# A change to a kernel

A Trainium2 kernel in raw Bass. Each change is traced through the code before it is run; then its result is given, and at the end why.

## The inputs

From the reference program:

~~~python
kernel_name = 'mk_xattn_ffn_d2_seqx_r8_b41c50'
~~~

The reference program's inputs, by name, type and shape:

~~~text
x: float32 [128, 64, 128]
ctx_1024: float32 [128, 64, 128]
L0_xattn_Wq: float32 [128, 128]
L0_xattn_Wk: float32 [128, 128]
L0_xattn_Wv: float32 [128, 128]
L0_xattn_gru_wih: float32 [384, 128]
L0_xattn_gru_whh: float32 [384, 128]
L0_xattn_gru_bih: float32 [384]
L0_xattn_gru_bhh: float32 [384]
L0_xattn_slot_norm_w: float32 [128]
L0_xattn_input_norm_w: float32 [128]
L0_ffn_router_w: float32 [8, 128]
L0_ffn_rg: float32 [8, 128, 512]
L0_ffn_ru: float32 [8, 128, 512]
L0_ffn_rd: float32 [8, 512, 128]
L0_ffn_sg: float32 [128, 1024]
L0_ffn_su: float32 [128, 1024]
L0_ffn_sd: float32 [1024, 128]
L1_xattn_igate_kernel: float32 [384, 8]
L1_xattn_igate_bias: float32 [8]
L1_xattn_fgate_kernel: float32 [384, 8]
L1_xattn_fgate_bias: float32 [8]
L1_ffn_gate_w: float32 [8, 128]
L1_ffn_expert_bias: float32 [8]
L1_ffn_w_up: float32 [8, 176, 128]
L1_ffn_w_down: float32 [8, 128, 176]
L1_ffn_shared_w_up: float32 [176, 128]
L1_ffn_shared_w_down: float32 [128, 176]
~~~

## The kernel

This version passes the check below. Parts that the changes do not touch are left out, as marked.

~~~python
from contextlib import ExitStack
import concourse.bass as bass
from concourse import mybir
ALU = mybir.AluOpType
ACT = mybir.ActivationFunctionType
AX = mybir.AxisListType
F32 = mybir.dt.float32
BF16 = mybir.dt.bfloat16
I32 = mybir.dt.int32
P = 128
BATCH, SLOTS, D = 128, 64, 128
TOKENS = BATCH * SLOTS
TILES = TOKENS // P
CT = 4
CHUNKS = TILES // CT
PAIRS = CHUNKS // 2
ITERS = 3
STEPS = 2 * ITERS
W = CT * P
NE = 8
FILLS = 20
# ... lines 22 to 31 left out
def program(nc, ins, out, stop_after=None):
    with ExitStack() as ctx:
        phase = [ctx]
        def sb(name, shape, dt=F32):
            return phase[-1].enter_context(nc.sbuf_tensor(name, shape, dt))
        def psum(name):
            return ctx.enter_context(nc.psum_tensor(name, [P, 512], F32))
# ... lines 39 to 42 left out
        def lasting_sem(name):
            return ctx.enter_context(nc.semaphore(name))
# ... lines 45 to 53 left out
        identity = sb("identity", [P, P])
# ... lines 55 to 62 left out
        slot_w = sb("slot_w", [P, 1]); input_w = sb("input_w", [P, 1])
        key_fold = sb("key_fold", [P, P])
        value_fold = sb("value_fold", [P, 3 * P])
        router_wT = sb("router_wT", [P, NE])
        x1R = sb("x1R", [P, TILES, D])
        logitR = sb("logitR", [P, TILES, NE])
# ... lines 69 to 77 left out
        phase.append(ctx.enter_context(ExitStack()))
# ... lines 79 to 81 left out
        phase.append(ctx.enter_context(ExitStack()))
# ... lines 83 to 86 left out
        xin = two("xin", [P, CT, D]); xres = two("xres", [P, CT, D]); pin = two("pin", [P, CT, D])
        PT = two("PT", [P, W]); kT = four("kT", [P, W]); vw = four("vw", [P, CT, 3 * P])
# ... lines 89 to 96 left out
        slots_tm = two("slots_tm", [P, CT, D]); x2s = two("x2s", [P, CT, D]); x2Ts = two("x2Ts", [P, W])
# ... lines 98 to 102 left out
        bank_t = [psum("bank_t0"), psum("bank_t1")]
# ... lines 104 to 109 left out
        s_vv = sem("pre_variances"); s_rr = sem("pre_rstd"); s_pn = sem("ctx_normed"); s_xn = sem("x_normed")
        s_fill = sem("transit_filled"); s_drain = sem("transit_drained")
        s_sq = sem("h_squared")
        s_ss = sem("square_sums"); s_rd = sem("slot_rstd_spread"); s_rsb = sem("slot_rstd_copied"); s_cd = sem("column_recip_spread"); s_cb = sem("column_recip_broadcast"); s_s = sem("scores_multiplied"); s_ssv = sem("square_sums_eps"); s_rs = sem("slot_rstd")
        s_sc = sem("scores_scaled"); s_mx = sem("score_max"); s_sub = sem("scores_shifted"); s_e = sem("score_exp")
        s_sum = sem("exp_sums"); s_rec = sem("exp_sum_recip"); s_a = sem("attn_ready")
        s_cs = sem("column_sums"); s_ce = sem("column_sums_eps"); s_cr = sem("column_sums_recip"); s_a2 = sem("attn_normed")
# ... lines 117 to 119 left out
        s_zd = sem("z_times_n"); s_h = sem("h_updated")
        s_x1 = sem("x1_ready"); s_tst = sem("x1_stats"); s_tmv = sem("x1_mean_var"); s_tv = sem("x1_var_eps")
        s_tr2 = sem("x1_rstd"); s_x2 = sem("x2_ready"); s_rv = sem("router_rms_input"); s_rva = sem("router_rms_square")
        s_rx = sem("router_rms"); s_x1c = sem("x1_copied"); s_x2c = sem("x2_copied"); s_x2tc = sem("x2_turned_copied")
# ... lines 124 to 128 left out
        def wait(eng, semaphore, value):
            if not (isinstance(value, int) and value <= 0):
                eng.wait_ge(semaphore, value)
        def number(step):
            i, _, it, b = step
            return STEPS * i + 2 * it + b + 1
        def following(step, steps, last):
            i, p, it, b = step
            at = 2 * it + b + steps
# ... lines 138 to 150 stand in the diff
            with eng.Fori(0, PAIRS // 2 - 1) as u:
                body(2 * u + 1, 1, False, False)
                body(2 * u + 2, 0, False, False)
            body(PAIRS - 1, 1, False, True)
            epilogue()
        def stored_w(sp):
            loads = [(wq[:], ins["L0_xattn_Wq"]), (wk[:], ins["L0_xattn_Wk"]), (wv[:], ins["L0_xattn_Wv"]),
                     (wihT[:], ins["wihT"]), (whhT[:], ins["whhT"]),
                     (gru_b[:, 0:3], ins["bihT"]), (gru_b[:, 3:6], ins["bhhT"]),
                     (slot_w[:], ins["L0_xattn_slot_norm_w"].rearrange("(p o) -> p o", o=1)),
                     (input_w[:], ins["L0_xattn_input_norm_w"].rearrange("(p o) -> p o", o=1)),
                     (router_wT[:], ins["routerT"])]
            for dst, src in loads:
                sp.dma_start(dst, src).then_inc(s_w, 16)
            return 16 * len(loads)
        W_A = 160
        with nc.Block() as block:
            @block.sync
            def _(sp):
                assert stored_w(sp) == W_A
                for b in range(2):
                    sp.dma_start(pin[b][:], ctx_d[b]).then_inc(s_p[b], 16)
                    sp.dma_start(xin[b][:], x_d[b]).then_inc(s_x[b], 16)
# ... lines 174 to 176 left out
                for k in range(NE * CAP // 1024):
                    sp.dma_start(dispatched[1024 * k:1024 * k + 1024].rearrange("(p r) d -> p (r d)", p=P),
                                 zeros).then_inc(s_zero, 16)
# ... lines 180 to 188 stand in the diff
                        sp.wait_ge(s_x1, 2 * i + b - 1)
                        sp.dma_start(xres[b][:], x_d[2 * i + b]).then_inc(s_xr[b], 16)
                load(1)
                with sp.Fori(2, PAIRS) as i:
                    load(i)
                    load_residual(i - 1)
                load_residual(PAIRS - 1)
            @block.gpsimd
            def _(pool):
                nc.gpsimd.memset(zeros, 0.0).then_inc(s_zeros, 1)
                nc.gpsimd.memset(identity[:], 1.0).then_inc(s_memset, 1)
# ... lines 200 to 202 left out
                nc.gpsimd.affine_select(out=identity[:], in_=identity[:], compare_op=ALU.is_equal, fill=0.0, base=0,
                                        pattern=[[-1, P]], channel_multiplier=1).then_inc(s_id, 1)
                pool.wait_ge(s_const, 6)
                for k, semaphore in enumerate((s_x1c, s_x2c, s_x2tc)):
                    nc.gpsimd.memset(credit[:, k:k + 1], 0.0).then_inc(semaphore, 2)
                def slot_rstd(step):
                    n, b = number(step), step[3]
                    pool.wait_ge(s_ssv, n)
                    nc.gpsimd.tensor_tensor(rs[b][:], ssv[b][:], minus_half[:, 0:CT], ALU.pow).then_inc(s_rs, 1)
                def input_rstd(i, b):
# ... lines 213 to 216 left out
                    nc.gpsimd.tensor_tensor(pin[b][:], pin[b][:],
                                            rr[b][:, 0:CT].unsqueeze(2).to_broadcast([P, CT, D]),
                                            ALU.mult).then_inc(s_pn, 1)
                def x1_rstd(i, b):
# ... lines 221 to 224 left out
                    nc.gpsimd.tensor_copy(x1R[:, bass.ds((2 * i + b) * CT, CT), :], slots_tm[b][:]).then_inc(s_x1c, 1)
                def x2_kept(i, b):
                    g = 2 * i + b + 1
                    pool.wait_ge(s_rv, g)
                    nc.gpsimd.tensor_tensor(routeR[:, bass.ds((2 * i + b) * CT, CT)], rv[b][:], minus_half[:, 0:CT],
                                            ALU.pow).then_inc(s_rx, 1)
# ... lines 231 to 237 stand in the diff
                    for b in range(2):
                        input_rstd(0, b)
                    for b in range(2):
                        slot_rstd((0, 0, 0, b))
                def body(i, p, first, last):
                    for at in range(STEPS):
# ... lines 244 to 248 left out
                        if first:
                            continue
                        if at in (0, 1):
# ... lines 252 to 259 stand in the diff
                        x1_rstd(PAIRS - 1, b)
                    for b in range(2):
                        x2_kept(PAIRS - 1, b)
                        x2_turned_kept(PAIRS - 1, b)
                pairs_in_turn(pool, prologue, body, epilogue)
            @block.scalar
            def _(act):
                act.wait_ge(s_fold, 2)
                nc.scalar.activation(key_fold[:], bank_t[0][:, 0:P], ACT.Identity, scale=input_w[:, 0:1]).then_inc(s_folded, 1)
                nc.scalar.activation(value_fold[:], bank_t[1][:, 0:3 * P], ACT.Identity,
                                     scale=input_w[:, 0:1]).then_inc(s_folded, 1)
                act.wait_ge(s_folded, 2)
                nc.scalar.activation(gate_bias[:, 3:4], gru_b[:, 2:3], ACT.Identity).then_inc(s_drain, 1)
                nc.scalar.activation(gate_bias[:, 2:3], gru_b[:, 5:6], ACT.Identity, scale=0.5).then_inc(s_drain, 1)
                nc.scalar.activation(act_scratch[:, 0:1], gru_b[:, 0:1], ACT.Identity).then_inc(s_tr, 1)
                nc.scalar.activation(act_scratch[:, 1:2], gru_b[:, 0:1], ACT.Identity).then_inc(s_hnb, 1)
# ... lines 276 to 307 stand in the diff
                def hidden_part(step):
                    act.wait_ge(s_hn, number(step))
                    nc.scalar.activation(hnb[step[3]][:], bank_hn[:], ACT.Identity, bias=gate_bias[:, 2:3],
                                         scale=0.5).then_inc(s_hnb, 1)
                def exponentials(step):
# ... lines 313 to 323 stand in the diff
                    exponentials((0, 0, 0, 0))
                def body(i, p, first, last):
                    for at in range(STEPS):
                        step = (i, p, at // 2, at % 2)
                        n = number(step)
                        other, again = following(step, 1, last), following(step, 2, last)
                        act.wait_ge(s_gr, n)
                        nc.scalar.activation(rgate[:], bank_r[:], ACT.Tanh, bias=gate_bias[:, 0:1],
                                             scale=0.5).then_inc(s_tr, 1)
                        act.wait_ge(s_t2, n + 1)
                        nc.scalar.activation(ngate[:], t1[:], ACT.Tanh, bias=gate_bias[:, 3:4]).then_inc(s_n, 1)
                        act.wait_ge(s_gz, n)
                        nc.scalar.activation(zgate[:], bank_z[:], ACT.Tanh, bias=gate_bias[:, 1:2],
# ... lines 337 to 368 stand in the diff
                nc.vector.memset(batch_ones[:], 0.0).then_inc(s_cleared, 1)
                v.wait_ge(s_cleared, 1)
                nc.vector.memset(batch_ones[0:64, 0:64], 1.0).then_inc(s_const, 1)
                nc.vector.memset(batch_ones[64:128, 64:128], 1.0).then_inc(s_const, 1)
                v.wait_ge(s_id, 1)
                nc.vector.tensor_copy(fold_eye[0:64, :], identity[0:64, 0:64]).then_inc(s_const, 1)
                nc.vector.tensor_copy(fold_eye[64:128, :], identity[64:128, 64:128]).then_inc(s_const, 1)
# ... lines 376 to 385 left out
                def input_stats(i, b):
                    g = 2 * i + b + 1
                    v.wait_ge(s_x[b], 16 * i + 16)
                    for j in range(CT):
                        nc.vector.bn_stats(stats[b][:, CT + j, :], xin[b][:, j, :])
                    v.wait_ge(s_p[b], 16 * i + 16)
                    for j in range(CT):
                        last = nc.vector.bn_stats(stats[b][:, j, :], pin[b][:, j, :])
                    last.then_inc(s_xst, 1)
                    v.wait_ge(s_xst, g)
                    nc.vector.memset(carrier[:], 0.0)
                    for j in range(2 * CT):
                        last = nc.vector.bn_aggr(mv[b][:, j, :], stats[b][:, j, :])
                    last.then_inc(s_xmv, 1)
                    v.wait_ge(s_xmv, g)
                    nc.vector.tensor_tensor(vv[b][:, 0:CT], mv[b][:, 0:CT, 0], mv[b][:, 0:CT, 0], ALU.mult).then_inc(s_pss, 1)
                    v.wait_ge(s_pss, 2 * g - 1)
                    nc.vector.scalar_tensor_tensor(vv[b][:, 0:CT], vv[b][:, 0:CT], RMS_EPS, mv[b][:, 0:CT, 1], ALU.add,
                                                   ALU.add).then_inc(s_pss, 1)
                    v.wait_ge(s_pss, 2 * g)
                    nc.vector.tensor_scalar(vv[b][:, CT:2 * CT], mv[b][:, CT:2 * CT, 1], LN_EPS, None, ALU.add).then_inc(s_vv, 1)
                def input_normed(i, b):
                    g = 2 * i + b + 1
                    v.wait_ge(s_rr, g)
                    for j in range(CT):
                        last = nc.vector.tensor_scalar(xin[b][:, j, :], xin[b][:, j, :], mv[b][:, CT + j, 0:1],
                                                       rr[b][:, CT + j:CT + j + 1], ALU.subtract, ALU.mult)
                    last.then_inc(s_xn, 1)
                def square_sums(step):
                    n, b = number(step), step[3]
                    v.wait_ge(s_ss, n)
                    nc.vector.tensor_scalar(ssv[b][:], bank_s[b][:, 256:256 + CT], 4.0 * D * RMS_EPS, None,
                                            ALU.add).then_inc(s_ssv, 1)
                def slot_rstd_spread(step):
                    n, b = number(step), step[3]
                    v.wait_ge(s_rs, n)
                    nc.vector.tensor_tensor(rs_diag[b][:], fold_eye[:].unsqueeze(1).to_broadcast([P, CT, 64]),
                                            rs[b][:].unsqueeze(2).to_broadcast([P, CT, 64]),
                                            ALU.mult).then_inc(s_rd, 1)
                def shift_scores(step):
                    n, b = number(step), step[3]
# ... lines 427 to 437 left out
                def softmax(step):
                    n, b = number(step), step[3]
# ... lines 440 to 449 left out
                def column_recip(step):
                    n, b = number(step), step[3]
# ... lines 452 to 459 left out
                def context_norm(step):
                    n, b = number(step), step[3]
# ... lines 462 to 467 left out
                def candidate(step):
                    n, b = number(step), step[3]
                    v.wait_ge(s_tr, n + 1)
                    v.wait_ge(s_hnb, n + 1)
                    nc.vector.scalar_tensor_tensor(t1[:], rgate[:], 1.0, hnb[b][:], ALU.add,
                                                   ALU.mult).then_inc(s_t1, 1)
# ... lines 474 to 485 stand in the diff
                    v.wait_ge(s_kp, n)
                    v.wait_ge(s_zd, n)
                    nc.vector.scalar_tensor_tensor(h[b][p][:], kept[:], 0.5, ngate[:], ALU.mult,
# ... lines 489 to 495 stand in the diff
                    for j in range(CT):
                        last = nc.vector.bn_stats(tstats[b][:, j, :], slots_tm[b][:, j, :])
                    last.then_inc(s_tst, 1)
# ... lines 499 to 505 left out
                def x2_normed(i, b):
                    g = 2 * i + b + 1
                    v.wait_ge(s_tr2, g)
                    v.wait_ge(s_x2c, g)
                    for j in range(CT):
                        last = nc.vector.tensor_scalar(x2s[b][:, j, :], slots_tm[b][:, j, :],
                                                       tmv[b][:, j, 0:1], tr[b][:, j:j + 1], ALU.subtract, ALU.mult)
                    last.then_inc(s_x2, 1)
                    nc.vector.tensor_tensor(rv[b][:], tr[b][:], tr[b][:], ALU.mult).then_inc(s_rva, 1)
                    v.wait_ge(s_rva, 2 * g - 1)
                    nc.vector.tensor_tensor(rv[b][:], rv[b][:], tmv[b][:, :, 1], ALU.mult).then_inc(s_rva, 1)
                    v.wait_ge(s_rva, 2 * g)
                    nc.vector.tensor_scalar(rv[b][:], rv[b][:], F32_EPS, None, ALU.add).then_inc(s_rv, 1)
                def prologue():
                    for b in range(2):
                        input_stats(0, b)
                    for b in range(2):
                        input_normed(0, b)
                    for b in range(2):
                        square_sums((0, 0, 0, b))
                    for b in range(2):
                        slot_rstd_spread((0, 0, 0, b))
# ... lines 528 to 530 left out
                    column_recip(begin)
                    context_norm(begin)
                def body(i, p, first, last):
                    for at in range(STEPS):
# ... lines 535 to 563 stand in the diff
                    for b in range(2):
                        x2_normed(PAIRS - 1, b)
                pairs_in_turn(v, prologue, body, epilogue)
            @block.tensor
            def _(pe):
                pe.wait_ge(s_w, W_A)
                pe.wait_ge(s_const, 6)
                pe.wait_ge(s_id, 1)
                nc.tensor.matmul(bank_t[0][:, 0:P], wk[:], wq[:], start=True, stop=True).then_inc(s_fold, 1)
# ... lines 573 to 612 stand in the diff
                    pe.wait_ge(s_sq, n)
                    for j in range(CT):
                        last = nc.tensor.matmul(bank_s[b][:, 256 + j:257 + j], hsq[b][:, j * P:(j + 1) * P], ones1[:],
                                                start=True, stop=True)
                    last.then_inc(s_ss, 1)
                def slot_scores(step):
                    i, p, it, b = step
                    n = number(step)
# ... lines 621 to 623 left out
                    for j in range(CT):
                        for q in range(2):
                            at = j * P + 64 * q
                            last = nc.tensor.matmul(bank_s[b][half(q), 256 + 64 * j:320 + 64 * j],
                                                    kT[b][p][:, at:at + 64], h[b][p][:, at:at + 64], start=True, stop=True)
                    last.then_inc(s_s, 1)
                def hidden_gate(step, gate):
                    i, p, it, b = step
                    bank, weight, read = ((bank_r, 0, s_tr), (bank_z, 1, s_tz), (bank_hn, 2, s_hnb))[gate]
                    pe.wait_ge(read, number(step))
                    last = nc.tensor.matmul(bank[:], whhT[:, weight * P:(weight + 1) * P], h[b][p][:], start=True,
                                            stop=(gate == 2), skip_group_check=True)
                    if gate == 2:
                        last.then_inc(s_hn, 1)
                def column_sums(step):
                    n, b = number(step), step[3]
                    pe.wait_ge(s_a, n)
                    for j in range(CT):
                        last = nc.tensor.matmul(bank_s[b][:, j:j + 1], attn[b][:, j, :], ones1[:], start=True, stop=True)
                    last.then_inc(s_cs, 1)
                def column_spread(step):
                    n, b = number(step), step[3]
                    pe.wait_ge(s_cd, n)
                    nc.tensor.matmul(bank_s[b][:, 0:256], batch_ones[:], cs_diag[b][:].rearrange("p j k -> p (j k)"),
                                     start=True, stop=True).then_inc(s_cb, 1)
                def input_gate(step, gate):
                    i, p, it, b = step
                    n = number(step)
                    bank, done = ((bank_r, s_gr), (bank_z, s_gz), (bank_xn, s_gx))[gate]
                    if gate == 0:
                        pe.wait_ge(s_a2, n)
                    if gate == 2:
                        pe.wait_ge(s_t2, n)
                    for j in range(CT):
                        last = nc.tensor.matmul(bank[:, j * P:(j + 1) * P], vw[b][p][:, j, gate * P:(gate + 1) * P],
                                                attn[b][:, j, :], start=(gate == 2), stop=True,
# ... lines 660 to 670 stand in the diff
                    for gate in (0, 2, 1):
                        hidden_gate(begin, gate)
                    slot_scores(begin)
                    column_sums(begin)
                    column_spread(begin)
                def body(i, p, first, last):
                    for at in range(STEPS):
                        step = (i, p, at // 2, at % 2)
                        other, again = following(step, 1, last), following(step, 2, last)
                        input_gate(step, 0)
                        input_gate(step, 2)
# ... lines 682 to 717 stand in the diff
        ranks = sb("ranks", [P, TILES, NE])
        before = sb("before", [P, P], BF16)
        ones_bf = sb("ones_bf", [P, P], BF16)
# ... lines 721 to 739 left out
        with nc.Block() as block:
# ... lines 741 to 746 left out
            def _(pool):
# ... lines 748 to 750 left out
                nc.gpsimd.affine_select(out=before[:], in_=before[:], compare_op=ALU.is_gt, fill=0.0, base=0,
# ... lines 752 to 754 left out
                for t in range(TILES):
                    for k in range(2):
                        nc.gpsimd.indirect_dma_start(
                            out=dispatched, out_offset=bass.IndirectOffsetOnAxis(ap=scatterR[:, k, t:t + 1], axis=0),
# ... lines 759 to 761 left out
            def _(act):
                act.wait_ge(s_ratio, 1)
                nc.scalar.activation(ratio[:], ratio[:], ACT.Exp).then_inc(s_exp, 1)
                with act.Fori(0, PAIRS) as i:
# ... lines 766 to 770 left out
            def _(v):
# ... lines 772 to 783 left out
                done(nc.vector.tensor_tensor(logit[:], logitR[:], spread(routeR[:]), ALU.mult))
# ... lines 785 to 795 left out
                totals = bank_t[1][:].rearrange("p (t e) -> p t e", e=NE)
# ... lines 797 to 832 left out
            def _(pe):
# ... lines 834 to 837 left out
                nc.tensor.matmul(bank_t[1][:], ones_bf[:], flat, start=True, stop=True).then_inc(s_rank, 1)
# ... lines 839 to 883 left out
        with nc.Block() as block:
# ... lines 885 to 912 left out
            def _(act):
                nc.scalar.activation(act_scratch[:, 0:1], gru_b[:, 0:1], ACT.Identity).then_inc(s_xgc, 1)
                nc.scalar.activation(act_scratch[:, 1:2], gru_b[:, 0:1], ACT.Identity).then_inc(s_xgc, 1)
                with act.Fori(0, NE // 2) as i:
                    for r in range(KG):
                        n = KG * i + r + 1
                        act.wait_ge(s_xgt, n)
                        nc.scalar.activation(xgT[r % 2][:], bank_t[r % 2][:, 0:GROUP], ACT.Identity).then_inc(s_xgc, 1)
# ... lines 921 to 1014 left out
        with nc.Block() as block:
# ... lines 1016 to 1054 left out
            def _(pool):
# ... lines 1056 to 1071 left out
                def gather(i, b):
# ... lines 1073 to 1075 left out
                    nc.gpsimd.tensor_copy(idx[b][:], gatherR[:, :, bass.ds(c * CT, CT)]).then_inc(D_["idx"], 1)
                    pool.wait_ge(D_["idx"], c + 1)
                    settle(pool, d_pool)
                    for j in range(CT):
                        for k in range(2):
                            nc.gpsimd.indirect_dma_start(
                                out=gb[b][:, j, k, :], out_offset=None, in_=expert_out,
                                in_offset=bass.IndirectOffsetOnAxis(ap=idx[b][:, k, j:j + 1], axis=0)).then_inc(d_gat[b], 16)
                def values(i, b):
                    c = 2 * i + b
                    pool.wait_ge(d_ct[b], 16 * i + 16)
                    wait(pool, D_["U"], c - 1)
                    settle(pool, d_pool)
                    for j in range(CT):
                        last = nc.gpsimd.tensor_copy(vaug[b][:, j, :, 0:HD],
                                                     ct[b][:, j, :].rearrange("p (h e) -> p h e", h=NH))
                    last.then_inc(D_["vcopy"], 1)
# ... lines 1093 to 1103 left out
            def _(act):
                nc.scalar.preload_act_table_set("natural_log_exp_and_others")
                act.wait_ge(D_["const"], 5)
                def rstd(i, b):
# ... lines 1108 to 1111 left out
                    nc.scalar.activation(drs[b][:], dln[b][:], ACT.Exp, scale=-0.5).then_inc(D_["rstd"], 1)
                def turned(i, b):
                    c = 2 * i + b
                    act.wait_ge(D_["ctT"], c + 1)
                    nc.scalar.activation(ckT[b][:], turn_bank[0][:], ACT.Identity).then_inc(D_["kTc"], 1)
                    act.wait_ge(D_["qT"], c + 1)
                    nc.scalar.activation(qT[b][:], turn_bank[1][:], ACT.Identity).then_inc(D_["qTc"], 1)
# ... lines 1119 to 1122 left out
                def gate_logs(i, b):
# ... lines 1124 to 1127 left out
                    nc.scalar.activation(fa[b][:], fa[b][:], ACT.Exp, scale=-1.0).then_inc(D_["exp"], 1)
                    act.wait_ge(D_["exp"], c + 1)
                    nc.scalar.activation(fa[b][:], fa[b][:], ACT.Ln, bias=1.0).then_inc(D_["ln1"], 1)
                def columns(i, b):
                    c = 2 * i + b
                    act.wait_ge(D_["rowsB"], c + 1)
                    nc.scalar.activation(gtm[b][:], small_bank[:, 0:TH], ACT.Identity).then_inc(D_["gtm"], 1)
                    nc.scalar.activation(enorm[b][:], small_bank[:, TH:2 * TH], ACT.Exp, scale=-1.0).then_inc(D_["en"], 1)
# ... lines 1136 to 1140 left out
                def body(i, b, more):
# ... lines 1142 to 1162 left out
                    nc.scalar.activation(fac[:], fac[:], ACT.Exp, scale=-0.5).then_inc(D_["f"], 1)
# ... lines 1164 to 1296 left out
            def _(pe):
                pe.wait_ge(D_["wsum"], 1)
                pe.wait_ge(D_["ones_v"], 3)
                def turn(i, b, part):
                    c = 2 * i + b
                    if part == 0:
                        pe.wait_ge(d_ct[b], 16 * i + 16)
                        wait(pe, D_["kTc"], c)
                        src, done = ct[b], "ctT"
                    else:
                        pe.wait_ge(D_["qn"], c + 1)
                        wait(pe, D_["qm"], c)
                        src, done = qn[b], "qT"
# ... lines 1310 to 1322 left out
                def rows_of_gates(i, b):
# ... lines 1324 to 1326 left out
                    nc.tensor.transpose(small_bank[0:TH, P:2 * P], ig[b][:].rearrange("p j e -> p (j e)"),
                                        identity[:]).then_inc(D_["rowsT"], 1)
                def columns(i, b):
# ... lines 1330 to 1333 left out
                    nc.tensor.transpose(small_bank[:, TH:2 * TH], cmrow[b][:].rearrange("p q t -> p (q t)"),
                                        identity[0:TH, 0:TH]).then_inc(D_["rowsB"], 1)
# ... lines 1336 to 1341 left out
                def body(i, b, more):
# ... lines 1343 to 1349 left out
                    def values(j):
                        for hh in range(NH):
                            for q in range(2):
                                at = ((j % 2) * NH + hh) * (HD + 1)
                                last = nc.tensor.matmul(u_bank[j // 2][half(q), at:at + HD + 1], cmat[half(q), j, hh, :],
                                                        vaug[b][half(q), j, hh, :], start=True, stop=True)
                        if j == CT - 1:
                            last.then_inc(D_["U"], 1)
# ... lines 1358 to 1427 left out
        with nc.Block() as block:
            @block.sync
            def _(sp):
# ... lines 1431 to 1454 left out
                for b in range(2):
                    sp.wait_ge(e_store[b], 16 * PAIRS)
            @block.gpsimd
            def _(pool):
# ... lines 1459 to 1463 left out
                for part in range(3):
                    pool.wait_ge(E_["const"], part + 1)
# ... lines 1466 to 1474 left out
                def lay_parts(c):
                    wait(pool, E_["partsT"], c)
                    settle(pool, e_pool)
                    nc.gpsimd.tensor_copy(parts[:], partsR[:, bass.ds(c * CT, CT), :]).then_inc(E_["laid"], 1)
# ... lines 1479 to 1483 left out
            def _(act):
# ... lines 1485 to 1488 left out
                nc.scalar.activation(ers[:], eln[:], ACT.Exp, scale=-0.5).then_inc(E_["rstd"], 1)
                def turned(i, b):
                    c = 2 * i + b
                    act.wait_ge(E_["turn"], c + 1)
                    wait(act, E_["gate"], c - 1)
                    wait(act, E_["kept"], c - 1)
                    nc.scalar.activation(xeT[b][:], turn_bank[b][:], ACT.Identity).then_inc(E_["turned"], 1)
                def exponentials(i, b, more):
# ... lines 1497 to 1499 left out
                    act.wait_ge(E_["gate"], c + 1)
                    nc.scalar.activation(sc[:, bass.ds(c * CT, CT), :].rearrange("p j e -> p (j e)"),
                                         gate_out[b][:, 0:CT * NE], ACT.Exp, scale=-1.0).then_inc(E_["exp"], 1)
                chunks_in_turn(act, lambda: turned(0, 0), exponentials)
                def scores_turned(c):
                    act.wait_ge(E_["partsT"], c + 1)
                    nc.scalar.activation(scT[:], small_bf[0:3 * NE, 0:W], ACT.Identity).then_inc(E_["scoresT"], 1)
# ... lines 1507 to 1520 left out
            def _(v):
# ... lines 1522 to 1524 left out
                nc.vector.tensor_copy(ident_bf[:], identity[:]).then_inc(E_["cast"], 1)
# ... lines 1526 to 1584 left out
                def output(c, b, rounds):
                    v.wait_ge(E_["down"], c + 1)
                    wait(v, e_store[b], 16 * rounds)
                    nc.vector.tensor_tensor(yout[b][:], sum_bank[b][:].rearrange("p (j d) -> p j d", d=D),
                                            x1R[:, bass.ds(c * CT, CT), :], ALU.add).then_inc(E_["out"], 1)
# ... lines 1590 to 1608 left out
            def _(pe):
# ... lines 1610 to 1617 left out
                def gates(i, b, more):
# ... lines 1619 to 1626 left out
                    last.then_inc(E_["gate"], 1)
# ... lines 1628 to 1666 left out
                def body(i, b, more):
                    c = 2 * i + b
                    def up(k):
                        wait(pe, E_["relu"], KA * c + k - 1)
                        bank = hid_bank[k % 2]
# ... lines 1672 to 1720 left out
    for name, value in laid.items():
# ... lines 1722 to 1728 left out
~~~

## The check

Each version is built for the chip and then run in the instruction-level simulator with its race detector on. The run must end, and the outputs must be finite and agree with the reference within bounds. A version can fail by a data race, a semaphore race, a deadlock, NaN or inf, wrong values, a read of memory that it has not written, or a refusal by the build. The simulator fills memory that was never written with NaN and refuses most reads of bytes that still belong to an earlier tile.

## Change 1, to the kernel above

~~~diff
--- before.py
+++ after.py
@@ -138,13 +138,33 @@
             if at < STEPS:
                 return (i, p, at // 2, at % 2)
             return None if last else (i + 1, 1 - p, 0, at - STEPS)
-        T_SLOTS, T_X2, T_X, T_CTX, T_KEY, T_VALUE = (0, 1), (2, 4), (6, 13), (7, 14), (8, 15), (9, 16)
-        FIRST_FILLS = FILLS - T_X[0]
-        def fill_number(i, q):
+        PLAN = ([("slots", 0)], [("slots", 1)],
+                [("x", 0), ("ctx", 0)], [("key", 0)],
+                [("x2", 0), ("value", 0, 0)], [("logits", 0), ("value", 0, 1)],
+                [("x2", 1), ("value", 0, 2)], [("logits", 1), ("value", 0, 3)],
+                [("x", 1), ("ctx", 1)], [("key", 1)],
+                [("value", 1, 0), ("value", 1, 1)], [("value", 1, 2), ("value", 1, 3)])
+        PLACES = [what for part in PLAN for what in part]
+        assert len(PLACES) == FILLS
+        def prepares(what):
+            return what[0] in ("x", "ctx", "key", "value")
+        PREPARING = [what for what in PLACES if prepares(what)]
+        FINISHING = [what for what in PLACES if not prepares(what)]
+        def fill_number(i, *what):
             if isinstance(i, int) and i < 0:
-                return q - T_X[0]
-            missing = FIRST_FILLS if isinstance(i, int) and i == PAIRS else 0
-            return FILLS * i + q + FIRST_FILLS - T_X[0] - missing
+                return PREPARING.index(what)
+            if isinstance(i, int) and i == 0:
+                return len(PREPARING) + PREPARING.index(what)
+            if isinstance(i, int) and i == PAIRS:
+                return 2 * len(PREPARING) + FILLS * (i - 2) + len(FINISHING) + FINISHING.index(what)
+            if isinstance(i, int) and i == PAIRS - 1:
+                return 2 * len(PREPARING) + FILLS * (i - 1) + FINISHING.index(what)
+            return FILLS * i + 2 * len(PREPARING) - FILLS + PLACES.index(what)
+        def transit_bank(i, *what):
+            at = fill_number(i, *what) if isinstance(i, int) else PLACES.index(what)
+            return bank_t[at % 2]
+        def planned(part, first, last):
+            return [what for what in PLAN[part] if (prepares(what) and not last) or (not prepares(what) and not first)]
         def pairs_in_turn(eng, prologue, body, epilogue):
             prologue()
             body(0, 0, True, False)
@@ -180,9 +200,9 @@
                 sp.wait_ge(s_zero, 16 * (NE * CAP // 1024))
                 def load(i):
                     for b in range(2):
-                        sp.wait_ge(s_fill, fill_number(i - 2, T_X[b]) + 1)
+                        sp.wait_ge(s_fill, fill_number(i - 2, "x", b) + 1)
                         sp.dma_start(xin[b][:], x_d[2 * i + b]).then_inc(s_x[b], 16)
-                        sp.wait_ge(s_fill, fill_number(i - 2, T_CTX[b]) + 1)
+                        sp.wait_ge(s_fill, fill_number(i - 2, "ctx", b) + 1)
                         sp.dma_start(pin[b][:], ctx_d[2 * i + b]).then_inc(s_p[b], 16)
                 def load_residual(i):
                     for b in range(2):
@@ -231,7 +251,7 @@
                     pool.wait_ge(s_x2, g)
                     nc.gpsimd.tensor_copy(x2R[:, bass.ds((2 * i + b) * CT, CT), :], x2s[b][:]).then_inc(s_x2c, 1)
                 def x2_turned_kept(i, b):
-                    pool.wait_ge(s_drain, fill_number(i + 1, T_X2[b]) + 3)
+                    pool.wait_ge(s_drain, fill_number(i + 1, "x2", b) + 3)
                     nc.gpsimd.tensor_copy(x2TR[:, bass.ds(2 * i + b, 1), :].rearrange("p o w -> p (o w)"),
                                           x2Ts[b][:]).then_inc(s_x2tc, 1)
                 def prologue():
@@ -252,8 +272,8 @@
                             x1_rstd(i - 1, at)
                         if at in (1, 2):
                             x2_kept(i - 1, at - 1)
-                        if at in (2, 3):
-                            x2_turned_kept(i - 1, at - 2)
+                        if at in (3, 4):
+                            x2_turned_kept(i - 1, at - 3)
                 def epilogue():
                     pool.wait_ge(s_zero, 16 * (NE * CAP // 1024))
                     for b in range(2):
@@ -276,32 +296,35 @@
                 nc.scalar.activation(act_scratch[:, 2:3], gru_b[:, 0:1], ACT.Identity).then_inc(s_tz, 1)
                 act.wait_ge(s_bias, 3)
                 act.wait_ge(s_drain, 2)
-                def drain(i, q, out_ap, in_ap, **kw):
-                    act.wait_ge(s_fill, fill_number(i, q) + 1)
-                    return nc.scalar.activation(out_ap, in_ap, ACT.Identity, **kw).then_inc(s_drain, 1)
-                def drain_x(i, p, b):
-                    drain(i, T_X[b], h[b][1 - p][:], bank_t[T_X[b] % 2][:], scale=2.0)
-                def drain_ctx(i, b):
-                    drain(i, T_CTX[b], PT[b][:], bank_t[T_CTX[b] % 2][:])
-                def drain_keys(i, p, b):
-                    drain(i, T_KEY[b], kT[b][1 - p][:], bank_t[T_KEY[b] % 2][:], scale=slot_w[:, 0:1])
-                def drain_values(i, p, b):
-                    for j in range(CT):
-                        q = T_VALUE[b] + j
-                        drain(i, q, vw[b][1 - p][:, j, :], bank_t[q % 2][:, 0:3 * P])
-                def drain_slots(i, b):
-                    act.wait_ge(s_x1c, 2 * i + b - 1)
-                    drain(i, T_SLOTS[b], slots_tm[b][:].rearrange("p j d -> p (j d)"), bank_t[T_SLOTS[b] % 2][:], scale=0.5)
-                def drain_x2(i, b):
+                def drain(i, p, what):
+                    name, b = what[0], what[1]
                     c = 2 * i - 2 + b
-                    act.wait_ge(s_x2tc, c + 1)
-                    drain(i, T_X2[b], x2Ts[b][:], bank_t[T_X2[b] % 2][:])
-                    drain(i, T_X2[b] + 1, logitR[:, bass.ds(c * CT, CT), :].rearrange("p j e -> p (j e)"),
-                          bank_t[(T_X2[b] + 1) % 2][:, 0:CT * NE])
+                    if name == "slots":
+                        act.wait_ge(s_x1c, c + 1)
+                    if name == "x2":
+                        act.wait_ge(s_x2tc, c + 1)
+                    act.wait_ge(s_fill, fill_number(i, *what) + 1)
+                    bank = transit_bank(i, *what)
+                    if name == "slots":
+                        out_ap, in_ap, scale = slots_tm[b][:].rearrange("p j d -> p (j d)"), bank[:], 0.5
+                    elif name == "x2":
+                        out_ap, in_ap, scale = x2Ts[b][:], bank[:], 1.0
+                    elif name == "logits":
+                        out_ap = logitR[:, bass.ds(c * CT, CT), :].rearrange("p j e -> p (j e)")
+                        in_ap, scale = bank[:, 0:CT * NE], 1.0
+                    elif name == "x":
+                        out_ap, in_ap, scale = h[b][1 - p][:], bank[:], 2.0
+                    elif name == "ctx":
+                        out_ap, in_ap, scale = PT[b][:], bank[:], 1.0
+                    elif name == "key":
+                        out_ap, in_ap, scale = kT[b][1 - p][:], bank[:], slot_w[:, 0:1]
+                    else:
+                        out_ap, in_ap, scale = vw[b][1 - p][:, what[2], :], bank[:, 0:3 * P], 1.0
+                    nc.scalar.activation(out_ap, in_ap, ACT.Identity, scale=scale).then_inc(s_drain, 1)
                 def squared(step, initial=None):
                     i, p, it, b = step
                     if it == 0:
-                        act.wait_ge(s_drain, fill_number(i - 1, T_X[b]) + 3)
+                        act.wait_ge(s_drain, fill_number(i - 1, "x", b) + 3)
                     else:
                         act.wait_ge(s_h, number(step) - 2)
                     nc.scalar.activation(hsq[b][:], h[b][p][:], ACT.Square).then_inc(s_sq, 1)
@@ -313,11 +336,8 @@
                     act.wait_ge(s_sub, number(step))
                     nc.scalar.activation(score[step[3]][:], score[step[3]][:], ACT.Exp).then_inc(s_e, 1)
                 def prologue():
-                    for b in range(2):
-                        drain_x(-1, 1, b)
-                        drain_ctx(-1, b)
-                        drain_keys(-1, 1, b)
-                        drain_values(-1, 1, b)
+                    for what in PREPARING:
+                        drain(-1, 1, what)
                     for b in range(2):
                         squared((0, 0, 0, b))
                     hidden_part((0, 0, 0, 0))
@@ -337,32 +357,17 @@
                                              scale=0.5).then_inc(s_tz, 1)
                         if other:
                             exponentials(other)
-                        if at in (0, 1) and not first:
-                            drain_slots(i, at)
-                        if at in (2, 3) and not first:
-                            drain_x2(i, at - 2)
-                        if at == 3 and not last:
-                            drain_x(i, p, 0)
-                            drain_ctx(i, 0)
-                        if at == 4 and not last:
-                            drain_values(i, p, 0)
-                            drain_x(i, p, 1)
-                        if at == 5 and not last:
-                            drain_ctx(i, 1)
+                        for what in planned(2 * at, first, last):
+                            drain(i, p, what)
                         if again:
                             squared(again)
                         if other:
                             hidden_part(other)
-                        if at == 3 and not last:
-                            drain_keys(i, p, 0)
-                        if at == 5 and not last:
-                            drain_keys(i, p, 1)
-                            drain_values(i, p, 1)
+                        for what in planned(2 * at + 1, first, last):
+                            drain(i, p, what)
                 def epilogue():
-                    for b in range(2):
-                        drain_slots(PAIRS, b)
-                    for b in range(2):
-                        drain_x2(PAIRS, b)
+                    for what in FINISHING:
+                        drain(PAIRS, 0, what)
                 pairs_in_turn(act, prologue, body, epilogue)
             @block.vector
             def _(v):
@@ -474,12 +479,15 @@
                     v.wait_ge(s_t1, n)
                     v.wait_ge(s_gx, n)
                     nc.vector.tensor_tensor(t1[:], bank_xn[:], t1[:], ALU.add).then_inc(s_t2, 1)
-                def update(step):
+                def keep_share(step):
                     i, p, it, b = step
                     n = number(step)
                     v.wait_ge(s_tz, n + 1)
                     nc.vector.scalar_tensor_tensor(kept[:], zgate[:], 1.0, h[b][p][:], ALU.add,
                                                    ALU.mult).then_inc(s_kp, 1)
+                def update(step):
+                    i, p, it, b = step
+                    n = number(step)
                     v.wait_ge(s_n, n)
                     nc.vector.scalar_tensor_tensor(ngate[:], zgate[:], -1.0, ngate[:], ALU.add,
                                                    ALU.mult).then_inc(s_zd, 1)
@@ -489,7 +497,7 @@
                                                    ALU.subtract).then_inc(s_h, 1)
                 def x1_stats(i, b):
                     g = 2 * i + b + 1
-                    v.wait_ge(s_drain, fill_number(i + 1, T_SLOTS[b]) + 3)
+                    v.wait_ge(s_drain, fill_number(i + 1, "slots", b) + 3)
                     v.wait_ge(s_xr[b], 16 * i + 16)
                     nc.vector.tensor_tensor(slots_tm[b][:], slots_tm[b][:], xres[b][:], ALU.add).then_inc(s_x1, 1)
                     v.wait_ge(s_x1, g)
@@ -535,29 +543,30 @@
                         step = (i, p, at // 2, at % 2)
                         other, again = following(step, 1, last), following(step, 2, last)
                         candidate(step)
+                        if at == 1 and not last:
+                            input_normed(i + 1, 0)
+                        if at == 4 and not last:
+                            input_normed(i + 1, 1)
+                        if at in (2, 3) and not first:
+                            x2_normed(i - 1, at - 2)
                         if other:
                             shift_scores(other)
-                        if at in (1, 2) and not first:
-                            x2_normed(i - 1, at - 1)
-                        if at in (0, 3) and not last:
-                            input_stats(i + 1, at // 3)
-                        if at == 4 and not last:
-                            input_normed(i + 1, 1)
-                        update(step)
+                        keep_share(step)
                         if other:
                             softmax(other)
-                        if again:
-                            square_sums(again)
+                        update(step)
                         if other:
                             column_recip(other)
                         if again:
-                            slot_rstd_spread(again)
+                            square_sums(again)
+                        if at in (0, 3) and not last:
+                            input_stats(i + 1, at // 3)
                         if other:
                             context_norm(other)
                         if at in (0, 1) and not first:
                             x1_stats(i - 1, at)
-                        if at == 2 and not last:
-                            input_normed(i + 1, 0)
+                        if again:
+                            slot_rstd_spread(again)
                 def epilogue():
                     for b in range(2):
                         x1_stats(PAIRS - 1, b)
@@ -573,40 +582,37 @@
                 nc.tensor.matmul(bank_t[1][:, 0:3 * P], wv[:], wihT[:], start=True, stop=True).then_inc(s_fold, 1)
                 pe.wait_ge(s_folded, 2)
                 pe.wait_ge(s_bias, 3)
-                def fill(i, q):
-                    pe.wait_ge(s_drain, fill_number(i, q) + 1)
-                    return bank_t[q % 2]
-                def transposes(i, q, src):
-                    bank = fill(i, q)
-                    for j in range(CT):
-                        last = nc.tensor.transpose(bank[:, j * P:(j + 1) * P], src(j), identity[:])
-                    last.then_inc(s_fill, 1)
-                def turn_x(i, b):
-                    pe.wait_ge(s_xn, 2 * i + b + 3)
-                    transposes(i, T_X[b], lambda j: xin[b][:, j, :])
-                def turn_ctx(i, b):
-                    pe.wait_ge(s_pn, 2 * i + b + 3)
-                    transposes(i, T_CTX[b], lambda j: pin[b][:, j, :])
-                def keys(i, b):
-                    pe.wait_ge(s_drain, fill_number(i, T_CTX[b]) + 3)
-                    bank = fill(i, T_KEY[b])
-                    nc.tensor.matmul(bank[:], key_fold[:], PT[b][:], start=True, stop=True).then_inc(s_fill, 1)
-                def values(i, b):
-                    for j in range(CT):
-                        bank = fill(i, T_VALUE[b] + j)
-                        nc.tensor.matmul(bank[:, 0:3 * P], PT[b][:, j * P:(j + 1) * P], value_fold[:],
-                                         start=True, stop=True).then_inc(s_fill, 1)
-                def turn_slots(i, p, b):
-                    pe.wait_ge(s_h, STEPS * (i - 1) + 2 * (ITERS - 1) + b + 1)
-                    transposes(i, T_SLOTS[b], lambda j: h[b][1 - p][:, j * P:(j + 1) * P])
-                def turn_x2(i, b):
-                    pe.wait_ge(s_x2, 2 * (i - 1) + b + 1)
-                    transposes(i, T_X2[b], lambda j: x2s[b][:, j, :])
-                    pe.wait_ge(s_drain, fill_number(i, T_X2[b]) + 3)
-                    bank = fill(i, T_X2[b] + 1)
-                    for j in range(CT):
-                        last = nc.tensor.matmul(bank[:, j * NE:(j + 1) * NE], x2Ts[b][:, j * P:(j + 1) * P],
-                                                router_wT[:], start=True, stop=True)
+                def fill(i, p, what):
+                    name, b = what[0], what[1]
+                    if name == "slots":
+                        pe.wait_ge(s_h, STEPS * (i - 1) + 2 * (ITERS - 1) + b + 1)
+                    elif name == "x2":
+                        pe.wait_ge(s_x2, 2 * (i - 1) + b + 1)
+                    elif name == "logits":
+                        pe.wait_ge(s_drain, fill_number(i, "x2", b) + 3)
+                    elif name == "x":
+                        pe.wait_ge(s_xn, 2 * i + b + 3)
+                    elif name == "ctx":
+                        pe.wait_ge(s_pn, 2 * i + b + 3)
+                    else:
+                        pe.wait_ge(s_drain, fill_number(i, "ctx", b) + 3)
+                    pe.wait_ge(s_drain, fill_number(i, *what) + 1)
+                    bank = transit_bank(i, *what)
+                    if name == "key":
+                        last = nc.tensor.matmul(bank[:], key_fold[:], PT[b][:], start=True, stop=True)
+                    elif name == "value":
+                        j = what[2]
+                        last = nc.tensor.matmul(bank[:, 0:3 * P], PT[b][:, j * P:(j + 1) * P], value_fold[:],
+                                                start=True, stop=True)
+                    elif name == "logits":
+                        for j in range(CT):
+                            last = nc.tensor.matmul(bank[:, j * NE:(j + 1) * NE], x2Ts[b][:, j * P:(j + 1) * P],
+                                                    router_wT[:], start=True, stop=True)
+                    else:
+                        for j in range(CT):
+                            src = {"slots": h[b][1 - p][:, j * P:(j + 1) * P], "x2": x2s[b][:, j, :],
+                                   "x": xin[b][:, j, :], "ctx": pin[b][:, j, :]}[name]
+                            last = nc.tensor.transpose(bank[:, j * P:(j + 1) * P], src, identity[:])
                     last.then_inc(s_fill, 1)
                 def square_sums(step):
                     n, b = number(step), step[3]
@@ -660,11 +666,8 @@
                                                 skip_group_check=True)
                     last.then_inc(done, 1)
                 def prologue():
-                    for b in range(2):
-                        turn_x(-1, b)
-                        turn_ctx(-1, b)
-                        keys(-1, b)
-                        values(-1, b)
+                    for what in PREPARING:
+                        fill(-1, 1, what)
                     for b in range(2):
                         square_sums((0, 0, 0, b))
                     begin = (0, 0, 0, 0)
@@ -682,36 +685,21 @@
                         if other:
                             slot_scores(other)
                         input_gate(step, 1)
-                        if at in (0, 1) and not first:
-                            turn_slots(i, p, at)
-                        if at in (2, 3) and not first:
-                            turn_x2(i, at - 2)
-                        if at == 3 and not last:
-                            turn_x(i, 0)
-                            turn_ctx(i, 0)
-                        if at == 4 and not last:
-                            values(i, 0)
-                            turn_x(i, 1)
-                        if at == 5 and not last:
-                            turn_ctx(i, 1)
+                        if other:
+                            for gate in (0, 2, 1):
+                                hidden_gate(other, gate)
+                        for what in planned(2 * at, first, last):
+                            fill(i, p, what)
+                        if other:
+                            column_sums(other)
+                            column_spread(other)
                         if again:
                             square_sums(again)
-                        if other:
-                            column_sums(other)
-                            hidden_gate(other, 0)
-                            column_spread(other)
-                            hidden_gate(other, 2)
-                            hidden_gate(other, 1)
-                        if at == 3 and not last:
-                            keys(i, 0)
-                        if at == 5 and not last:
-                            keys(i, 1)
-                            values(i, 1)
+                        for what in planned(2 * at + 1, first, last):
+                            fill(i, p, what)
                 def epilogue():
-                    for b in range(2):
-                        turn_slots(PAIRS, 0, b)
-                    for b in range(2):
-                        turn_x2(PAIRS, b)
+                    for what in FINISHING:
+                        fill(PAIRS, 0, what)
                 pairs_in_turn(pe, prologue, body, epilogue)
         end_phase()
         phase.append(ctx.enter_context(ExitStack()))
~~~

### Trace

1. Diff inventory, in order.
- Numbering: `PLAN`, `PLACES`, `PREPARING`, `FINISHING` and a new `fill_number`, `transit_bank`, `planned`; these govern `s_fill`, `s_drain` and the bank `bank_t[0/1]`.
- sync: `load(i)` waits on `s_fill` through the new numbers before refilling `xin[b]`, `pin[b]`.
- gpsimd: `x2_turned_kept` moves from at 2, 3 to at 3, 4 and waits on a new `s_drain` number.
- scalar: one `drain`; writes `slots_tm`, `x2Ts`, `logitR`, `h`, `PT`, `kT`, `vw`.
- vector: `update` is split into `keep_share` and `update`; `input_normed`, `x2_normed`, `input_stats`, `square_sums`, `slot_rstd_spread` move.
- tensor: one `fill`; hidden gates and column sums move.

2. Places. PLACES: slots0=0, slots1=1, x0=2, ctx0=3, key0=4, x2_0=5, v00=6, logits0=7, v01=8, x2_1=9, v02=10, logits1=11, v03=12, x1=13, ctx1=14, key1=15, v10..v13=16..19. That is 20, so `assert len(PLACES) == FILLS` holds. PREPARING has 14: x0, ctx0, key0, v00..v03, x1, ctx1, key1, v10..v13. FINISHING has 6. TILES=64, CHUNKS=16, PAIRS=8.

3. True issue order by pair. The prologue fills 0..13. `body(0, 0, True, False)` filters out FINISHING, so pair 0 fills 14..27. Pair 1 has all 20, 28..47; the symbolic formula gives 20·1+28−20+0=28, which agrees. Pair 6 ends at 20·6+8+19=147. Pair 7 as an int gives 28+20·6+0=148, and the epilogue 28+120+6=154. Does each branch agree with the PE order? For int arguments yes, and for symbols 1..6 yes.

4. Bank parity: an even 20i+8 leaves the place's parity, so `PLACES.index(what)` modulo 2 is right for pairs 1..6; int pairs use the true number. PE and ACT both call `transit_bank(i, *what)` in the same list order. Fill k waits for `s_drain` ≥ k+1; two starting increments on `s_drain` make that k−1 drains finished, numbers 0..k−2, which frees the bank. Closed by `pe.wait_ge(s_drain, fill_number(i, *what) + 1)`.

5. Which callers can pass a symbol whose value is 0? The `i == 0` branch is taken only if `isinstance(i, int)`. ACT, PE, Pool and DVE run pair 0 as a Python int in `pairs_in_turn`, and their `Fori` bodies carry 2u+1 and 2u+2, values 1..6. `squared` for (i+1, …) uses `i - 1`, which is the body's own pair: int 0 in body 0, symbolic from 1 upward afterwards. `x1_stats(i - 1, at)` and `x2_turned_kept(i - 1, …)` add 1 back. Those are all consistent.

6. The sync engine differs: `with sp.Fori(2, PAIRS) as i: load(i)` and `load` uses `fill_number(i - 2, "x", b)`. On the loop's first trip i−2 has the value 0, but it is a loop expression, so the last return line applies: 20·0+28−20+place.
- x0: 8+2=10, wait `s_fill` ≥ 11. The true fill is 14+0, so 15 is required.
- ctx0: 8+3=11, wait ≥ 12. True 14+1, so 16 is required.
- x1: 8+13=21, wait ≥ 22; true 14+7=21. Agrees.
- ctx1: 22, wait ≥ 23; true 14+8=22. Agrees.
The old formula gave 20i+q+8 with x at q=6, that is 14 at pair 0: there, the skipped finishing places all preceded the preparing ones. In the new plan they are interleaved, so the shift of 6 is not yet reached at x0 and ctx0.

7. Does anything else hold that load back? `load(1)` waits `s_fill` ≥ 1, 2 for b=0 and 8, 9 for b=1, all met within the prologue. It then issues chunk 2 to `xin[0]` and `pin[0]`. The next sync instruction is `load(2)` with `s_fill` ≥ 11; the prologue alone raises `s_fill` to 14. `load_residual(i - 1)` comes after `load(i)`. So chunk 4's DMA into `xin[0]` may start as soon as the eleventh prologue fill is done, before body 0 transposes chunk 2.

8. Chunk 2's users of `xin[0]`: `input_stats(1, 0)` reads it at at=0 of body 0 and `input_normed(1, 0)` reads and rewrites it at at=1. Then PE's `("x", 0)` in part 2 transposes it, fill 14, the fifteenth increment. None precedes `s_fill`=11. DMA writes for chunk 4 are unordered with those accesses. They are also unordered with chunk 2's own DMA write: sync never waits on `s_x[0]` there, and the Trainium skill's DMA page states that two DMAs through the same engine are not ordered. `pin[0]` has the same fault with 12 against 16, against the Pool multiply in place.

9. Does the fault also touch semaphores? Both DMAs raise `s_x[0]`; `v.wait_ge(s_x[b], 16 * i + 16)` at i=1 needs 32, and chunk 4's partial increments can help meet it. That is a second symptom of the same early issue, arising as the overlapping transfers land.

10. Remaining places. Could a deadlock stop the run earlier? Prologue PREPARING order equals the old order per b (x, ctx, key, four values), with PE and ACT walking it in the same order; no circular wait is printed there. In body 0, x0 in part 2 needs `s_xn` from `input_normed(1, 0)` on DVE at at=1, issued after `candidate(step)` at at=1; that needs only gates issued by PE before part 2. No cycle is seen.

11. Overwrite of `h[b][1 - p]`: slots fills precede x fills on PE, and the x drain waits for `s_fill` of the x fill, so the tenant is gone. Moving `keep_share` ahead keeps `v.wait_ge(s_tz, n + 1)` and the `s_kp` wait before the `h` write. `x2Ts` is protected by `act.wait_ge(s_x2tc, c + 1)`. Operands are the old ones; bank use and dtypes are unchanged, and `scale=1.0` is an ordinary immediate.

12. Weighing. The number for x0 and ctx0 in the first trip of sync's loop is 4 too small on any schedule, and no other printed wait orders the DMA. The earliest symptom should be an unordered write on `xin[0]` or `pin[0]`; a mixed wait on `s_x[0]` ranks second, and wrong values would only follow if no detector spoke. A data race is expected.

Verdict before the run: it fails with a data race (chance of passing: 3 in 100).

### Result

The version failed with a data race.

~~~text
RaceCondition: Single-core race (core 0)
WRITE(xin0) without proper synchronization with prior op WRITE(xin0) that updates x_loaded0 to 32, but this WRITE only waited on x_loaded0 >= 16. Both are SDMA packets (numbered per (queue, engine) ring, over the whole run, in the order their producers registered them): prior is packets on HWDGE queue of SP (qSPDynamicHW) engines 0,1,2,3,4,5,6,7,8,9,10,11,12,13,14,15 (#26 on engine 0); current is packets on HWDGE queue of SP (qSPDynamicHW) engines 0,1,2,3,4,5,6,7,8,9,10,11,12,13,14,15 (#30 on engine 0): same ring (engine 0), but no packet from #26 up to (not including) #30 carries DMB or WB, a [cut]
Prior Instruction I-81 :  SP DMACopy wait:S[transit_filled]>=1 out=[dt.float32@xin0_set:[[512, 128], [128, 4], [1, 128]]] in=[dt.float32@in_x_dram_set+131072:[[128, 128], [16384, 4], [1, 128]]] queue=qSPDynamicHW mode=Copy oob_is_err=True cce_op=AluOpType.bypass single_packet=False ant_dge_precooked=True  update:S[x_loaded0]+=16
Current Instruction I-106 :  SP DMACopy out=[dt.float32@xin0_set:[[512, 128], [128, 4], [1, 128]], R64[SP_bcreg0_lo:SP_bcreg0_hi]] in=[dt.float32@in_x_dram_set:R[SP_tmp_104][[128, 128], [16384, 4], [1, 128]], R64[SP_bcreg0_lo:SP_bcreg0_hi]] queue=qSPDynamicHW mode=Copy oob_is_err=True cce_op=AluOpType.bypass single_packet=False ant_dge_precooked=True  update:S[x_loaded0]+=16
  F
~~~

## Trying a fix

Step 6 found it: I-81 is chunk 2's load (`transit_filled` >= 1, `x_loaded0` to 32), and I-106 is chunk 4's from the loop's first trip, released at 11 instead of 15. The message is cut. Peeling `load(2)` makes `i - 2` the integer 0, correcting `pin` too.

~~~diff
--- before.py
+++ after.py
@@ -210,5 +210,7 @@
                         sp.dma_start(xres[b][:], x_d[2 * i + b]).then_inc(s_xr[b], 16)
                 load(1)
-                with sp.Fori(2, PAIRS) as i:
+                load(2)
+                load_residual(1)
+                with sp.Fori(3, PAIRS) as i:
                     load(i)
                     load_residual(i - 1)
~~~

`load(2)` now waits for 15, 16, 22 and 23 fills, the true ends of pair 0's x and ctx transposes, and the loop passes pairs 1 to 5, where the symbolic formula holds. Load order is unchanged: `load_residual(1)` still follows `load(2)`, and body 0 needs neither. The remaining risk is a second fault in the moved vector and tensor work, resting partly on left-out lines; none shows in the printed waits. Chance of passing: 88 in 100.

The patched version passed the check.

The run confirms that giving `fill_number` the integer 0 for chunk 4's loads removes the race, and that the rest of the change passes with it; the patched version was not run on a chip. The patch cures the fault: it supplies the missing waits and gives up no part of the change and no overlap that was legal. No other printed caller passes a loop expression whose value is 0, but `fill_number` could still answer such a caller wrongly.

## Why change 1 failed

The deciding rule is the code's own count: a wait protects a buffer only if it counts at least up to the fill that last reads it, and a loop expression worth 0 is not caught by `isinstance(i, int) and i == 0`. The old `20 * i + q + 8` gave 14 at pair 0, which protected these loads. The Trainium skill's DMA page adds that being on the same queue does not order a later DMA's writes after an earlier DMA's writes. A chip could be harmed: chunk 4 can replace chunk 2 before it is used (not run).

The trace in hindsight. Step 6 decided it, by evaluating the symbolic return at 0 against the true fill; steps 7 and 8 then showed that nothing else holds chunk 4's load back. Step 11's remark that bank use is unchanged does not hold: `x2` of b=0, for example, moved from place 2 (`bank_t[0]`) to place 5 (`bank_t[1]`); the drain waits of step 4 still cover it. The second symptom in step 9, mixed increments on `s_x[0]`, is absent from the patched version, since the fifteenth fill already implies 32. That version keeps the new bank parity, drain order and vector order, so its pass answers the doubts of steps 4, 10 and 11 for the simulator only.

To carry over. When a fill-numbering function branches on `isinstance(i, int)` to treat the first pair specially, evaluate each caller's loop expression at its first trip, including engines whose loop bounds differ, and compare it with the real issue order.
